# A change to a kernel

A Trainium2 kernel in raw Bass. Each change is traced through the code before it is run; then its result is given, and at the end why.

## The inputs

From the reference program:

~~~python
kernel_name = 'mk_flamingo_gated_d1_seqx_r4_4e5f4d'
~~~

The reference program's inputs, by name, type and shape:

~~~text
x: float32 [8, 256, 512]
ctx_2048: float32 [8, 256, 512]
mask_BxS2_bk0: bool [8, 256]
g_xattn: float32 [1]
g_ffn: float32 [1]
L0_ffn_w_router: float32 [8, 512]
L0_ffn_w_gate: float32 [8, 192, 512]
L0_ffn_w_up: float32 [8, 192, 512]
L0_ffn_w_down: float32 [8, 512, 192]
~~~

## The kernel

This version passes the check below. Parts that the changes do not touch are left out, as marked.

~~~python
import concourse.bass as bass
from concourse import mybir
from concourse.alu_op_type import AluOpType as ALU
from contextlib import ExitStack
B, S, D = 8, 256, 512
T = B * S
E, I = 8, 192
NTK = 16
NT = 39
NTP = 40
KC = 4
DW = 520
ROWS = T + 128
NWG = 24
NU = NWG + 2 * E
NST = 3
EPS = 1e-5
SCALE = float(D) ** -0.5
def flamingo(nc, x, ctxn, ctxt, mask, gates, wr, wgu, wd1, wd2, cst, cstb, out):
    fp32 = mybir.dt.float32
    f32r = mybir.dt.float32r
    bf16 = mybir.dt.bfloat16
    i32 = mybir.dt.int32
    u32 = mybir.dt.uint32
    ACT = mybir.ActivationFunctionType
    AX = mybir.AxisListType
    x2s = nc.dram_tensor("x2s", [ROWS, DW], fp32, kind="Internal").ap()
    ctx = ExitStack()
    with ctx:
        def sb(name, shape, dt=fp32, where=None):
            return (where or ctx).enter_context(nc.sbuf_tensor(name, shape, dt))
        def pb(name):
            return ctx.enter_context(nc.psum_tensor(name, [128, 512], fp32))
        def sem(name):
            return ctx.enter_context(nc.semaphore(name))
# ... lines 36 to 42 left out
        CS = sb("CS", [128, 446])
        ident = CS[:, 0:128]
        io128 = CS[:, 128:256]
        tv = CS[:, 256:272]
        io8 = CS[:, 272:304].rearrange("p (i k e) -> p i k e", i=2, k=2)
# ... lines 48 to 51 left out
        rcol = CS[:, 338:339]
# ... lines 53 to 56 left out
        CB = sb("CB", [128, 264], bf16)
        tri = CB[:, 0:128]
        onesb = CB[:, 128:256]
        idb = CB[0:B, 256:264]
        WR = sb("WR", [128, KC, E])
        MV = sb("MV", [128, 4, 16])
        rs1 = sb("rs1", [128, 16])
        rs2 = sb("rs2", [128, 16])
        mv1 = sb("mv1", [128, 16, 2])
        mv2 = sb("mv2", [128, 16, 2])
        st = sb("st", [128, 2, 6])
        nmx = sb("nmx", [128, 16])
        rsum = sb("rsum", [128, 16])
        rinv = sb("rinv", [128, 16])
        GB = sb("GB", [128, 10])
        comb = sb("comb", [128, 16, E])
        Rn = sb("Rn", [128, 9, 2, E], bf16)
        MS = sb("MS", [128, 8, 2, E], bf16)
        IXI = sb("IXI", [128, NTP], i32)
        EJ = sb("EJ", [128, NTP, E])
        ER = sb("ER", [1, NTP], i32)
        a = ExitStack()
        X = sb("X", [128, 3, 2, D], where=a)
        CT = sb("CT", [128, 2, KC, S], where=a)
        CX = sb("CX", [128, 2, 2, D], where=a)
        XL = sb("XL", [128, D], where=a)
        XLT = sb("XLT", [128, 2, KC, 128], where=a)
        P = sb("P", [128, 2, S], where=a)
        PT = sb("PT", [128, 2, 2, 128], where=a)
        Y2 = sb("Y2", [128, 2, D], where=a)
        Y2T = sb("Y2T", [128, KC, 128], where=a)
        WS = sb("WS", [128, NST, 512], where=a)
        TA = sb("TA", [128, 4, 128], f32r, where=a)
        TB = sb("TB", [128, 4, 128], f32r, where=a)
        Z = Y2[:].rearrange("p i d -> p (i d)")[:, 0:DW]
# ... lines 92 to 98 left out
        L = sb("L", [128, 2, E], where=a)
        mx = sb("mx", [128, 2, 8], where=a)
        ix = sb("ix", [128, 2, 8], u32, where=a)
        ixf = sb("ixf", [128, 2, 2], where=a)
        dd = sb("dd", [128, 2, 1], where=a)
        e2 = sb("e2", [128, 2, 1], where=a)
        den = sb("den", [128, 2, 1], where=a)
        cc = sb("cc", [128, 2, 2], where=a)
        OH = sb("OH", [128, 2, 2, E], where=a)
        pbs = sb("pbs", [128, 2, E], where=a)
        pr = sb("pr", [128, 2, 2, E], where=a)
        sl = sb("sl", [128, 2, 2], where=a)
        Qi = sb("Qi", [128, 2, 2], i32, where=a)
        Qf = sb("Qf", [128, 2, 2], where=a)
        rr = sb("rr", [128, 2, 2], where=a)
# ... lines 114 to 120 left out
        selE = sb("selE", [128, NTP, E], bf16, where=a)
        eq8 = lte[:, 1, :]
        Tsb = sb("Tsb", [128, 128], where=a)
        zz = sb("zz", [128, NTP], where=a)
        a.close()
        b_ = ExitStack()
        NX = 3
        XG = sb("XG", [128, NX, DW], where=b_)
        XTh = sb("XTh", [128, 2, KC, 128], f32r, where=b_)
        XTl = sb("XTl", [128, 2, KC, 128], f32r, where=b_)
        SG = sb("SG", [128, 2, I], where=b_)
        H = sb("H", [128, 2, 256], where=b_)
        HTh = sb("HTh", [128, 2, 2, 128], f32r, where=b_)
        HTl = sb("HTl", [128, 2, 2, 128], f32r, where=b_)
        YT = sb("YT", [128, 3, D], where=b_)
        cj8 = sb("cj8", [128, 2, E], where=b_)
        cj = sb("cj", [128, 4], where=b_)
        b_.close()
        A0, A1, S0, S1, PO, PL, PC, PTB = [pb(n) for n in ("A0", "A1", "S0", "S1", "PO", "PL", "PC", "PTB")]
        SC = [S0, S1]
# ... lines 141 to 145 left out
        s_ws = [sem(f"s_ws{i}") for i in range(NST)]
        s_z = sem("s_z")
        s_zd = sem("s_zd")
        s_d = sem("s_d")
# ... lines 150 to 154 left out
        s_st1 = sem("s_st1")
        s_rs1 = sem("s_rs1")
        s_xl = sem("s_xl")
        s_t1 = sem("s_t1")
        s_xt = sem("s_xt")
        s_sc = sem("s_sc")
        s_mx = sem("s_mx")
# ... lines 162 to 166 left out
        s_st2 = sem("s_st2")
        s_rs2 = sem("s_rs2")
        s_y2 = sem("s_y2")
        s_t2 = sem("s_t2")
# ... lines 171 to 182 left out
        s_wl = sem("s_wl")
        s_so = sem("s_so")
        s_sy = [sem(f"s_sy{i}") for i in range(2)]
# ... lines 186 to 190 left out
        s_ixi = sem("s_ixi")
# ... lines 192 to 209 left out
        block = ctx.enter_context(nc.Block())
        def wunit(u):
            if u < NWG:
                return wgu[u], WGhf[:, 512 * u:512 * u + 512]
            e, second = (u - NWG) // 2, (u - NWG) % 2
            if second:
                return wd2[e], WD2[:, e, :]
            return wd1[e], WD1h[:, e, :]
        def units(s):
            return range(min(NU, 5 * s // 2), min(NU, 5 * (s + 1) // 2))
        STEPS = NTK + 6
        @block.sync
        def _(sp):
            sp.dma_start(CS[:, :], cst).then_inc(s_c, 16)
            sp.dma_start(X[:, 0, :, :], x[0]).then_inc(s_x[0], 16)
            sp.dma_start(mrow[:], mask).then_inc(s_m, 16)
            sp.dma_start(gr[:, :], gates).then_inc(s_m, 16)
            def loadx(b):
                if b >= 3:
                    sp.wait_ge(s_so, 16 * (b - 2))
                sp.dma_start(X[:, b % 3, :, :], x[b]).then_inc(s_x[b % 3], 16)
            def load(b):
                if b >= 2:
                    sp.wait_ge(s_sc, 2 * (b - 1))
                sp.dma_start(CT[:, b % 2, :, :], ctxt[b]).then_inc(s_ct[b % 2], 16)
                if b >= 2:
                    sp.wait_ge(s_pv, 2 * (b - 1))
                sp.dma_start(CX[:, b % 2, :, :], ctxn[b]).then_inc(s_cx[b % 2], 16)
            load(0)
            sp.dma_start(CB[:, :], cstb).then_inc(s_c, 16)
            sp.dma_start(WR[:, :, :], wr).then_inc(s_c, 16)
            loadx(1)
            load(1)
            loadx(2)
            sp.wait_ge(s_z, 1)
            sp.dma_start(x2s[T:ROWS, :], Z).then_inc(s_zd, 16)
            sp.dma_start(out[T:ROWS, :], Z[:, 0:D]).then_inc(s_zd, 16)
            for s in range(STEPS + 2):
                for u in units(s):
                    if u >= NST:
                        sp.wait_ge(s_wl, u - NST + 1)
                    sp.dma_start(WS[:, u % NST, :], wunit(u)[0]).then_inc(s_ws[u % NST], 16)
                t = s - 2
                if 0 <= t < NTK and t % 2 == 1:
                    b = t // 2
                    sp.wait_ge(s_x2, t + 1)
                    sp.dma_start(out[b * S:(b + 1) * S, :].rearrange("(p i) d -> p i d", i=2),
                                 X[:, b % 3, :, :]).then_inc(s_so, 16)
                t = s - 3
                if 0 <= t < NTK:
                    b, i = t // 2, t % 2
                    sp.wait_ge(s_y2, t + 1)
                    sp.dma_start(x2s[b * S:(b + 1) * S, 0:D].rearrange("(p i) d -> p i d", i=2)[:, i, :],
                                 Y2[:, t % 2, :]).then_inc(s_sy[t % 2], 16)
                    if i == 1 and b + 3 < B:
                        loadx(b + 3)
                if s >= 3 and (s - 3) % 2 == 0 and (s - 3) // 2 + 2 < B:
                    load((s - 3) // 2 + 2)
                if s >= 8 and s % 2 == 0 and (s - 8) // 2 < B:
                    b = (s - 8) // 2
                    sp.wait_ge(s_cb, b + 1)
                    sp.dma_start(x2s[b * S:(b + 1) * S, D:DW].rearrange("(p i) d -> p i d", i=2),
                                 comb[:, 2 * b:2 * b + 2, :]).then_inc(s_scb, 16)
        @block.gpsimd
        def _(pool):
# ... lines 275 to 277 left out
            def settle():
                if last[0]:
                    pool.wait_ge(*last[0])
            def rstd(mv, k, rs, s_in, s_out):
                last[0] = (s_out, k + 1)
                pool.wait_ge(s_in, k + 1)
                pool.tensor_tensor(out=rs[:, k:k + 1], in0=mv[:, k, 1:2], in1=mhalf, op=ALU.pow).then_inc(s_out, 1)
            def lo(u):
                pool.wait_ge(s_wh, u + 1)
                hi = wunit(u)[1]
                p = slice(0, 128)
                if u < NWG:
                    dst = WGlf[:, 512 * u:512 * u + 512]
                elif (u - NWG) % 2 == 0:
                    dst = WD1l[:, (u - NWG) // 2, :]
                else:
                    p = slice(64, 128)
                    dst = hi
                    settle()
                pool.tensor_tensor(out=dst[p], in0=WS[p, u % NST, :], in1=hi[p].bitcast(fp32),
                                   op=ALU.subtract).then_inc(s_wl, 1)
                last[0] = (s_wl, u + 1)
                if p.start:
                    settle()
            rstd(mv1, 0, rs1, s_st1, s_rs1)
            for s in range(STEPS):
                us = list(units(s))
                if s + 1 < NTK:
                    rstd(mv1, s + 1, rs1, s_st1, s_rs1)
                if us:
                    lo(us[0])
                if 0 <= s - 2 < NTK:
                    rstd(mv2, s - 2, rs2, s_st2, s_rs2)
                for u in us[1:]:
                    lo(u)
            pool.wait_ge(s_ixi, 1)
            pool.wait_ge(s_zd, 32)
            pool.wait_ge(s_sy[0], 16 * 8)
            pool.wait_ge(s_sy[1], 16 * 8)
            pool.wait_ge(s_scb, 16 * 8)
            pool.wait_ge(s_so, 16 * 8)
            def gather(j):
                if j >= NX:
                    pool.wait_ge(s_tx, j - NX + 1)
                    pool.wait_ge(s_cj, j - NX + 1)
                pool.indirect_dma_start(out=XG[:, j % NX, :], out_offset=None, in_=x2s,
                                        in_offset=bass.IndirectOffsetOnAxis(ap=IXI[:, j:j + 1], axis=0))\
                    .then_inc(s_g[j % NX], 16)
            for j in range(NX):
                gather(j)
            for j in range(NT):
# ... lines 329 to 334 left out
                if j + NX < NT:
                    gather(j + NX)
            pool.wait_ge(s_add, 16 * NT)
        @block.scalar
        def _(act):
            act.wait_ge(s_m, 32)
            act.activation(gt[:, :], gr[:, :], ACT.Tanh).then_inc(s_gt, 1)
            def ev1(k):
                act.wait_ge(s_t1, k + 1)
                if k >= 2:
                    act.wait_ge(s_sc, k - 1)
                act.activation(XLT[:, k % 2, :, :], A0[:, :].rearrange("p (k c) -> p k c", k=KC), ACT.Copy)\
                    .then_inc(s_xt, 1)
            def exp(k):
                act.wait_ge(s_mx, k + 1)
                if k >= 2:
                    act.wait_ge(s_tp, k - 1)
                act.activation(P[:, k % 2, :], SC[k % 2][:, 0:S], ACT.Exp, bias=nmx[:, k:k + 1], scale=SCALE,
                               accum_out=rsum[:, k:k + 1]).then_inc(s_ex, 1)
            def evp(k):
                act.wait_ge(s_tp, k + 1)
                if k >= 2:
                    act.wait_ge(s_pv, k - 1)
                act.activation(PT[:, k % 2, :, :], SC[k % 2][:, 256:512].rearrange("p (k c) -> p k c", k=2),
                               ACT.Copy).then_inc(s_pt, 1)
            def ev2(k):
                act.wait_ge(s_t2, k + 1)
                if k >= 1:
                    act.wait_ge(s_rt, k)
                act.activation(Y2T[:, :, :], A1[:, :].rearrange("p (k c) -> p k c", k=KC), ACT.Copy)\
                    .then_inc(s_y2t, 1)
            def hi(u):
                act.wait_ge(s_ws[u % NST], 16 * (u // NST + 1))
                act.activation(wunit(u)[1], WS[:, u % NST, :], ACT.Copy).then_inc(s_wh, 1)
            for s in range(STEPS):
                us = list(units(s))
                if 0 <= s - 2 < NTK:
                    evp(s - 2)
                if s < NTK:
                    ev1(s)
                if us:
                    hi(us[0])
                if 0 <= s - 1 < NTK:
                    exp(s - 1)
                for u in us[1:]:
                    hi(u)
                if 0 <= s - 3 < NTK:
                    ev2(s - 3)
                if s >= 6 and s % 2 == 0 and (s - 6) // 2 < B:
                    b = (s - 6) // 2
                    act.wait_ge(s_dd, b + 1)
                    if b:
                        act.wait_ge(s_cb, b)
                    act.activation(e2[:, :, :], dd[:, :, :], ACT.Exp).then_inc(s_e2, 1)
            act.wait_ge(s_ejp, 1)
            act.activation(EJ[:, :, :], PL[:, 0:NTP * E].rearrange("p (j e) -> p j e", e=E), ACT.Copy)\
                .then_inc(s_ej, 1)
            def xhi(j):
                act.wait_ge(s_tx, j + 1)
                if j >= 2:
                    act.wait_ge(s_gu, j - 1)
                act.activation(XTh[:, j % 2, :, :], (A0, A1)[j % 2][:, :].rearrange("p (k c) -> p k c", k=KC),
                               ACT.Copy).then_inc(s_xh, 1)
            def silu(j):
                act.wait_ge(s_gu, j + 1)
                if j >= 2:
                    act.wait_ge(s_h, j - 1)
                act.activation(SG[:, j % 2, :], SC[j % 2][:, 0:I], ACT.Silu).then_inc(s_sg, 1)
            def hhi(j):
                act.wait_ge(s_th, j + 1)
                if j >= 2:
                    act.wait_ge(s_dn, j - 1)
                act.activation(HTh[:, j % 2, :, :], (PC, PTB)[j % 2][:, 0:256].rearrange("p (k c) -> p k c", k=2),
                               ACT.Copy).then_inc(s_hh, 1)
            def yev(j):
                act.wait_ge(s_dn, j + 1)
                act.wait_ge(s_cj, j + 1)
                if j >= 3:
                    act.wait_ge(s_add, 16 * (j - 2))
                act.activation(YT[:, j % 3, :], (PO, PL)[j % 2][:, :], ACT.Copy, scale=cj[:, j % 4:j % 4 + 1])\
                    .then_inc(s_y, 1)
            xhi(0)
            for j in range(NT + 1):
                if j + 1 < NT:
                    xhi(j + 1)
                if j < NT:
                    silu(j)
                if j >= 1:
                    yev(j - 1)
                if j < NT:
                    hhi(j)
        @block.vector
        def _(dve):
            chain = [0]
            def link(ins):
                chain[0] += 1
                ins.then_inc(s_d, 1)
                dve.wait_ge(s_d, chain[0])
            link(dve.memset(Rn[:, 0, 0, :], 0.0))
            link(dve.memset(gv[:, :], 0.0))
            dve.wait_ge(s_c, 48)
            dve.wait_ge(s_m, 32)
            def stats(src, mv, k, s_out):
                link(dve.bn_stats(st[:, k % 2, :], src))
                link(dve.bn_aggr(mv[:, k, :], st[:, k % 2, :]))
                dve.tensor_scalar(mv[:, k, 1:2], mv[:, k, 1:2], EPS, None, ALU.add).then_inc(s_out, 1)
            def st1(k):
                if k % 2 == 0:
                    dve.wait_ge(s_x[(k // 2) % 3], 16 * (k // 6 + 1))
                stats(X[:, (k // 2) % 3, k % 2, :], mv1, k, s_st1)
            def xln(k):
                dve.wait_ge(s_rs1, k + 1)
                if k:
                    dve.wait_ge(s_t1, k)
                dve.tensor_scalar(XL[:, :], X[:, (k // 2) % 3, k % 2, :], mv1[:, k, 0:1], rs1[:, k:k + 1],
                                  ALU.subtract, ALU.mult).then_inc(s_xl, 1)
            def rowmax(k):
                dve.wait_ge(s_sc, k + 1)
                link(dve.reduce_max(nmx[:, k:k + 1], SC[k % 2][:, 0:S], AX.X))
                dve.tensor_scalar(nmx[:, k:k + 1], nmx[:, k:k + 1], -SCALE, None, ALU.mult).then_inc(s_mx, 1)
            def x2(k):
                dve.wait_ge(s_ex, k + 1)
                link(dve.reciprocal(rinv[:, k:k + 1], rsum[:, k:k + 1]))
                link(dve.tensor_tensor(rinv[:, k:k + 1], rinv[:, k:k + 1], GB[:, k // 2:k // 2 + 1], ALU.mult))
                dve.wait_ge(s_pv, k + 1)
                xt = X[:, (k // 2) % 3, k % 2, :]
                dve.scalar_tensor_tensor(out=xt, in0=PO[:, :], scalar=rinv[:, k:k + 1], in1=xt,
                                         op0=ALU.mult, op1=ALU.add).then_inc(s_x2, 1)
                dve.wait_ge(s_x2, k + 1)
                stats(xt, mv2, k, s_st2)
            def x2ln(k):
                dve.wait_ge(s_rs2, k + 1)
                if k == 0:
                    dve.wait_ge(s_zd, 32)
                if k >= 2:
                    dve.wait_ge(s_t2, k - 1)
                    dve.wait_ge(s_sy[k % 2], 16 * (k // 2))
                dve.tensor_scalar(Y2[:, k % 2, :], X[:, (k // 2) % 3, k % 2, :], mv2[:, k, 0:1], rs2[:, k:k + 1],
                                  ALU.subtract, ALU.mult).then_inc(s_y2, 1)
            def route1(b):
                dve.wait_ge(s_rt, 2 * b + 2)
                dve.tensor_copy(L[:, :, :], PL[:, 0:16].rearrange("p (i e) -> p i e", i=2)).then_inc(s_lc, 1)
                dve.wait_ge(s_lc, b + 1)
                for i in range(2):
                    link(dve.max(out=mx[:, i, :], in_=L[:, i, :]))
                for i in range(2):
                    link(dve.max_index(out=ix[:, i, :], in_max=mx[:, i, :], in_values=L[:, i, :]))
                if b:
                    dve.wait_ge(s_e2, b)
                dve.tensor_tensor(dd[:, :, :], mx[:, :, 1:2], mx[:, :, 0:1], ALU.subtract).then_inc(s_dd, 1)
                link(dve.tensor_copy(ixf[:, :, :], ix[:, :, 0:2]))
                link(dve.tensor_tensor(OH[:, :, :, :], io8, ixf[:, :, :].unsqueeze(3).to_broadcast([128, 2, 2, E]),
                                       ALU.is_equal))
                link(dve.tensor_tensor(MS[:, b, :, :], OH[:, :, 0, :], OH[:, :, 1, :], ALU.add))
                if b:
                    link(dve.tensor_tensor(Rn[:, b, 0, :], Rn[:, b - 1, 1, :], MS[:, b - 1, 1, :], ALU.add))
                dve.tensor_tensor(Rn[:, b, 1, :], Rn[:, b, 0, :], MS[:, b, 0, :], ALU.add).then_inc(s_ms, 1)
                dve.wait_ge(s_ms, b + 1)
                if b == B - 1:
                    dve.tensor_tensor(Rn[:, B, 0, :], Rn[:, b, 1, :], MS[:, b, 1, :], ALU.add).then_inc(s_ms, 1)
            def route2(b):
                dve.wait_ge(s_cum, b + 1)
                dve.tensor_tensor(pbs[:, :, :], PC[:, 0:16].rearrange("p (i e) -> p i e", i=2), eb16, ALU.add)\
                    .then_inc(s_cr, 1)
                dve.wait_ge(s_cr, b + 1)
                link(dve.tensor_tensor(pr[:, :, :, :], OH[:, :, :, :],
                                       pbs[:, :, :].unsqueeze(2).to_broadcast([128, 2, 2, E]), ALU.mult))
                link(dve.reduce_sum(sl[:, :, :], pr[:, :, :, :], AX.X))
                link(dve.tensor_scalar(Qi[:, :, :], sl[:, :, :], 1.0 / 128, -0.49609375, ALU.mult, ALU.add))
                link(dve.tensor_copy(Qf[:, :, :], Qi[:, :, :]))
                link(dve.scalar_tensor_tensor(out=rr[:, :, :], in0=Qf[:, :, :], scalar=-128.0, in1=sl[:, :, :],
                                              op0=ALU.mult, op1=ALU.add))
                if b:
                    dve.wait_ge(s_tab, b)
                for i in range(2):
                    for k in range(2):
                        n = 2 * i + k
                        dve.tensor_scalar(TA[:, n, :], io128, Qf[:, i, k:k + 1], None, ALU.is_equal)
                        last = dve.tensor_scalar(TB[:, n, :], io128, rr[:, i, k:k + 1],
                                                 tv[:, 2 * b + i:2 * b + i + 1], ALU.is_equal, ALU.mult)
                last.then_inc(s_oh, 1)
                dve.wait_ge(s_e2, b + 1)
                link(dve.tensor_scalar(den[:, :, :], e2[:, :, :], 1.0, None, ALU.add))
                link(dve.reciprocal(cc[:, :, 0:1], den[:, :, :]))
                link(dve.tensor_tensor(cc[:, :, 1:2], cc[:, :, 0:1], e2[:, :, :], ALU.mult))
                link(dve.tensor_scalar(cc[:, :, :], cc[:, :, :], GB[:, 8:9], None, ALU.mult))
                link(dve.tensor_tensor(pr[:, :, :, :], OH[:, :, :, :],
                                       cc[:, :, :].unsqueeze(3).to_broadcast([128, 2, 2, E]), ALU.mult))
                dve.tensor_tensor(comb[:, 2 * b:2 * b + 2, :], pr[:, :, 0, :], pr[:, :, 1, :], ALU.add)\
                    .then_inc(s_cb, 1)
                dve.wait_ge(s_cb, b + 1)
            st1(0)
            link(dve.tensor_scalar(mbf, mrow[:, :], 1e30, -1e30, ALU.mult, ALU.add))
            link(dve.tensor_reduce(va[:, :], mrow[:, :], AX.X, ALU.max))
            dve.tensor_scalar(mb[:, :], mbf, va[:, 0:1], None, ALU.mult).then_inc(s_mb, 1)
            dve.wait_ge(s_gt, 1)
            link(dve.tensor_scalar(gv[:, 0:8], ident[0:B, 0:B], va[:, 0:1], gt[:, 0:1], ALU.mult, ALU.mult))
            dve.tensor_scalar(gv[:, 8:9], ident[0:B, 0:1], gt[:, 1:2], None, ALU.mult).then_inc(s_gv, 1)
            xln(0)
            dve.wait_ge(s_gb, 1)
            dve.tensor_copy(GB[:, :], PC[:, 0:10]).then_inc(s_gbc, 1)
            dve.wait_ge(s_gbc, 1)
            for s in range(STEPS):
                if 0 <= s - 3 < NTK:
                    x2ln(s - 3)
                if s + 1 < NTK:
                    st1(s + 1)
                if 0 <= s - 1 < NTK:
                    rowmax(s - 1)
                if s + 1 < NTK:
                    xln(s + 1)
                if s >= 6 and s % 2 == 0 and (s - 6) // 2 < B:
                    route1((s - 6) // 2)
                if s >= 7 and s % 2 == 1 and (s - 7) // 2 < B:
                    route2((s - 7) // 2)
                if 0 <= s - 2 < NTK:
                    x2(s - 2)
            dve.wait_ge(s_cnt, 1)
            link(dve.tensor_scalar(nti[:, :], PC[:, 0:8], 1.0 / 128, 0.49609375, ALU.mult, ALU.add))
            link(dve.tensor_copy(ntf[:, :], nti[:, :]))
# ... lines 555 to 562 left out
            dve.tensor_tensor(selE[:, :, :], sel[:, :].unsqueeze(2).to_broadcast([128, NTP, E]),
                              eq8.unsqueeze(1).to_broadcast([128, NTP, E]), ALU.mult).then_inc(s_sel, 1)
            dve.wait_ge(s_ixp, 1)
            link(dve.tensor_scalar(zz[:, :], PC[:, 0:NTP], 0.0, rcol, ALU.is_equal, ALU.mult))
            dve.scalar_tensor_tensor(out=IXI[:, :], in0=PC[:, 0:NTP], scalar=float(T), in1=zz[:, :],
                                     op0=ALU.add, op1=ALU.add).then_inc(s_ixi, 1)
            dve.wait_ge(s_erp, 1)
            dve.tensor_copy(ER[:, :], PO[0:1, 0:NTP]).then_inc(s_er, 1)
            dve.wait_ge(s_ej, 1)
            def xlo(j):
                dve.wait_ge(s_xh, j + 1)
                dve.tensor_tensor(XTl[:, j % 2, :, :], (A0, A1)[j % 2][:, :].rearrange("p (k c) -> p k c", k=KC),
                                  XTh[:, j % 2, :, :].bitcast(fp32), ALU.subtract).then_inc(s_xlo, 1)
            def mul(j):
                dve.wait_ge(s_sg, j + 1)
                if j >= 2:
                    dve.wait_ge(s_th, j - 1)
                dve.tensor_tensor(H[:, j % 2, 0:I], SG[:, j % 2, :], SC[j % 2][:, I:2 * I], ALU.mult)
                dve.tensor_tensor(H[:, j % 2, I:256], SG[:, j % 2, 128:I], SC[j % 2][:, I + 128:2 * I], ALU.mult)\
                    .then_inc(s_h, 1)
            def hlo(j):
                dve.wait_ge(s_hh, j + 1)
                dve.tensor_tensor(HTl[:, j % 2, :, :],
                                  (PC, PTB)[j % 2][:, 0:256].rearrange("p (k c) -> p k c", k=2),
                                  HTh[:, j % 2, :, :].bitcast(fp32), ALU.subtract).then_inc(s_hl, 1)
            def coef(j):
                if j >= 4:
                    dve.wait_ge(s_y, j - 3)
                link(dve.tensor_tensor(cj8[:, j % 2, :], XG[:, j % NX, D:DW], EJ[:, j, :], ALU.mult))
                dve.reduce_sum(cj[:, j % 4:j % 4 + 1], cj8[:, j % 2, :], AX.X).then_inc(s_cj, 1)
            xlo(0)
            for j in range(NT):
                if j + 1 < NT:
                    xlo(j + 1)
                dve.wait_ge(s_g[j % NX], 16 * (j // NX + 1))
                coef(j)
                mul(j)
                hlo(j)
        @block.tensor
        def _(pe):
# ... lines 603 to 605 left out
            def t1(k):
                pe.wait_ge(s_xl, k + 1)
                if k:
                    pe.wait_ge(s_xt, k)
                for c in range(KC):
                    m = pe.transpose(A0[:, 128 * c:128 * c + 128], XL[:, 128 * c:128 * c + 128], ident)
                m.then_inc(s_t1, 1)
            def tp(k):
                pe.wait_ge(s_ex, k + 1)
                for c in range(2):
                    m = pe.transpose(SC[k % 2][:, 256 + 128 * c:384 + 128 * c],
                                     P[:, k % 2, 128 * c:128 * c + 128], ident)
                m.then_inc(s_tp, 1)
# ... lines 619 to 638 left out
            def t2(k):
                pe.wait_ge(s_y2, k + 1)
                if k:
                    pe.wait_ge(s_y2t, k)
                for c in range(KC):
                    m = pe.transpose(A1[:, 128 * c:128 * c + 128], Y2[:, k % 2, 128 * c:128 * c + 128], ident)
                m.then_inc(s_t2, 1)
            def rt(k):
                pe.wait_ge(s_y2t, k + 1)
                b, i = k // 2, k % 2
                if i == 0 and b:
                    pe.wait_ge(s_lc, b)
                for c in range(KC):
                    m = pe.matmul(PL[:, 8 * i:8 * i + 8], Y2T[:, c, :], WR[:, c, :], start=(c == 0), stop=(c == KC - 1))
                m.then_inc(s_rt, 1)
            def cum(b):
                pe.wait_ge(s_ms, b + 1)
                if b:
                    pe.wait_ge(s_cr, b)
                o = PC[:, 0:16]
                pe.matmul(o, tri, MS[:, b, :, :].rearrange("p i e -> p (i e)"), start=True, stop=False)
                pe.matmul(o, onesb, Rn[:, b, :, :].rearrange("p i e -> p (i e)"), start=False, stop=True)\
                    .then_inc(s_cum, 1)
            def tab(b):
                pe.wait_ge(s_oh, b + 1)
                for n in range(4):
                    m = pe.matmul(PTB[:, 0:128], TA[:, n, :], TB[:, n, :], start=(b == 0 and n == 0),
                                  stop=(b == B - 1 and n == 3))
                m.then_inc(s_tab, 1)
# ... lines 668 to 692 left out
            pe.matmul(PC[:, 0:NTP], Tsb[:, :], sel[:, :], start=True, stop=True).then_inc(s_ixp, 1)
            pe.matmul(PO[0:1, 0:NTP], eq, sel[:, :], start=True, stop=True).then_inc(s_erp, 1)
            pe.wait_ge(s_sel, 2)
            pe.matmul(PL[:, 0:NTP * E], onesb, selE[:, :, :].rearrange("p j e -> p (j e)"), start=True, stop=True)\
                .then_inc(s_ejp, 1)
            pe.wait_ge(s_er, 1)
            pe.wait_ge(s_wl, NU)
            pe.wait_ge(s_ixi, 1)
            def tx(j):
                pe.wait_ge(s_g[j % NX], 16 * (j // NX + 1))
                if j >= 2:
                    pe.wait_ge(s_xlo, j - 1)
                for c in range(KC):
                    m = pe.transpose((A0, A1)[j % 2][:, 128 * c:128 * c + 128],
                                     XG[:, j % NX, 128 * c:128 * c + 128], ident)
                m.then_inc(s_tx, 1)
            def gu(j, e):
                if j >= 2:
                    pe.wait_ge(s_h, j - 1)
                o = SC[j % 2][:, 0:2 * I]
                pe.wait_ge(s_xh, j + 1)
                for c in range(KC):
                    pe.matmul(o, XTh[:, j % 2, c, :], WGh[:, bass.ds(e, 1), c, :], start=(c == 0), stop=False)
                    pe.matmul(o, XTh[:, j % 2, c, :], WGl[:, bass.ds(e, 1), c, :], start=False, stop=False)
                pe.wait_ge(s_xlo, j + 1)
                for c in range(KC):
                    m = pe.matmul(o, XTl[:, j % 2, c, :], WGh[:, bass.ds(e, 1), c, :], start=False, stop=(c == KC - 1))
                m.then_inc(s_gu, 1)
            def th(j):
                pe.wait_ge(s_h, j + 1)
                if j >= 2:
                    pe.wait_ge(s_hl, j - 1)
                o = (PC, PTB)[j % 2]
                for c in range(2):
                    m = pe.transpose(o[:, 128 * c:128 * c + 128], H[:, j % 2, 128 * c:128 * c + 128], ident)
                m.then_inc(s_th, 1)
            def down(j, e):
                o = (PO, PL)[j % 2][:, :]
                if j >= 2:
                    pe.wait_ge(s_y, j - 1)
                elif j == 1:
                    pe.wait_ge(s_ej, 1)
                pe.wait_ge(s_hh, j + 1)
                pe.matmul(o, HTh[:, j % 2, 0, :], WD1h[:, bass.ds(e, 1), :], start=True, stop=False)
                pe.matmul(o, HTh[:, j % 2, 0, :], WD1l[:, bass.ds(e, 1), :], start=False, stop=False)
                pe.matmul(o, HTh[:, j % 2, 1, :], WD2[:, bass.ds(e, 1), :], start=False, stop=False)
                pe.wait_ge(s_hl, j + 1)
                pe.matmul(o, HTl[:, j % 2, 0, :], WD1h[:, bass.ds(e, 1), :], start=False, stop=False)
                pe.matmul(o, HTl[0:64, j % 2, 1, :], WD2[0:64, bass.ds(e, 1), :], start=False, stop=True)\
                    .then_inc(s_dn, 1)
            tx(0)
            prev = None
            for j in range(NT + 1):
                if j + 1 < NT:
                    tx(j + 1)
                if j < NT:
                    e = pe.value_load(ER[0:1, j:j + 1], min_val=0, max_val=E - 1)
                    gu(j, e)
                if j >= 1:
                    down(j - 1, prev)
                if j < NT:
                    th(j)
                    prev = e
def _consts():
# ... lines 757 to 763 left out
    c[:, 272:304] = np.tile(np.arange(8), 4)[None, :]
    c[:, 304:320] = np.tile(np.arange(8) * 2048, 2)[None, :]
# ... lines 766 to 774 left out
def kernel(**inputs):
# ... lines 776 to 804 left out
    for name, v in arrays.items():
        feed[f"in_{name}"] = v
        args.append(nc.dram_tensor(f"in_{name}", v.shape, mybir.dt.from_np(v.dtype), kind="ExternalInput").ap())
    args.append(nc.dram_tensor("out_0", (ROWS, D), mybir.dt.float32, kind="ExternalOutput").ap())
# ... lines 809 to 812 left out
~~~

## The check

Each version is built for the chip and then run in the instruction-level simulator with its race detector on. The run must end, and the outputs must be finite and agree with the reference within bounds. A version can fail by a data race, a semaphore race, a deadlock, NaN or inf, wrong values, a read of memory that it has not written, or a refusal by the build. The simulator fills memory that was never written with NaN and refuses most reads of bytes that still belong to an earlier tile.

## Change 1, to the kernel above

~~~diff
--- before.py
+++ after.py
@@ -13,7 +13,7 @@
 ROWS = T + 128
 NWG = 24
 NU = NWG + 2 * E
-NST = 3
+NST = 4
 EPS = 1e-5
 SCALE = float(D) ** -0.5
 def flamingo(nc, x, ctxn, ctxt, mask, gates, wr, wgu, wd1, wd2, cst, cstb, out):
@@ -59,9 +59,10 @@
         onesb = CB[:, 128:256]
         idb = CB[0:B, 256:264]
         WR = sb("WR", [128, KC, E])
-        MV = sb("MV", [128, 4, 16])
         rs1 = sb("rs1", [128, 16])
         rs2 = sb("rs2", [128, 16])
+        nb1 = sb("nb1", [128, 16])
+        nb2 = sb("nb2", [128, 16])
         mv1 = sb("mv1", [128, 16, 2])
         mv2 = sb("mv2", [128, 16, 2])
         st = sb("st", [128, 2, 6])
@@ -73,7 +74,6 @@
         Rn = sb("Rn", [128, 9, 2, E], bf16)
         MS = sb("MS", [128, 8, 2, E], bf16)
         IXI = sb("IXI", [128, NTP], i32)
-        EJ = sb("EJ", [128, NTP, E])
         ER = sb("ER", [1, NTP], i32)
         a = ExitStack()
         X = sb("X", [128, 3, 2, D], where=a)
@@ -121,10 +121,10 @@
         selE = sb("selE", [128, NTP, E], bf16, where=a)
         eq8 = lte[:, 1, :]
         Tsb = sb("Tsb", [128, 128], where=a)
-        zz = sb("zz", [128, NTP], where=a)
+        zz = P[:, 0, 0:NTP]
         a.close()
         b_ = ExitStack()
-        NX = 3
+        NX = 6
         XG = sb("XG", [128, NX, DW], where=b_)
         XTh = sb("XTh", [128, 2, KC, 128], f32r, where=b_)
         XTl = sb("XTl", [128, 2, KC, 128], f32r, where=b_)
@@ -133,6 +133,7 @@
         HTh = sb("HTh", [128, 2, 2, 128], f32r, where=b_)
         HTl = sb("HTl", [128, 2, 2, 128], f32r, where=b_)
         YT = sb("YT", [128, 3, D], where=b_)
+        EJ = sb("EJ", [128, NTP, E], where=b_)
         cj8 = sb("cj8", [128, 2, E], where=b_)
         cj = sb("cj", [128, 4], where=b_)
         b_.close()
@@ -155,6 +156,8 @@
         s_st1 = sem("s_st1")
         s_rs1 = sem("s_rs1")
         s_xl = sem("s_xl")
+        s_nb1 = sem("s_nb1")
+        s_nb2 = sem("s_nb2")
         s_t1 = sem("s_t1")
         s_xt = sem("s_xt")
         s_sc = sem("s_sc")
@@ -216,7 +219,7 @@
                 return wd2[e], WD2[:, e, :]
             return wd1[e], WD1h[:, e, :]
         def units(s):
-            return range(min(NU, 5 * s // 2), min(NU, 5 * (s + 1) // 2))
+            return range(min(NU, max(0, 5 * s // 2)), min(NU, max(0, 5 * (s + 1) // 2)))
         STEPS = NTK + 6
         @block.sync
         def _(sp):
@@ -244,11 +247,7 @@
             sp.wait_ge(s_z, 1)
             sp.dma_start(x2s[T:ROWS, :], Z).then_inc(s_zd, 16)
             sp.dma_start(out[T:ROWS, :], Z[:, 0:D]).then_inc(s_zd, 16)
-            for s in range(STEPS + 2):
-                for u in units(s):
-                    if u >= NST:
-                        sp.wait_ge(s_wl, u - NST + 1)
-                    sp.dma_start(WS[:, u % NST, :], wunit(u)[0]).then_inc(s_ws[u % NST], 16)
+            for s in range(STEPS):
                 t = s - 2
                 if 0 <= t < NTK and t % 2 == 1:
                     b = t // 2
@@ -301,14 +300,14 @@
                     settle()
             rstd(mv1, 0, rs1, s_st1, s_rs1)
             for s in range(STEPS):
-                us = list(units(s))
+                us = list(units(s - 1))
                 if s + 1 < NTK:
                     rstd(mv1, s + 1, rs1, s_st1, s_rs1)
-                if us:
-                    lo(us[0])
+                for u in us[:2]:
+                    lo(u)
                 if 0 <= s - 2 < NTK:
                     rstd(mv2, s - 2, rs2, s_st2, s_rs2)
-                for u in us[1:]:
+                for u in us[2:]:
                     lo(u)
             pool.wait_ge(s_ixi, 1)
             pool.wait_ge(s_zd, 32)
@@ -363,23 +362,50 @@
                     act.wait_ge(s_rt, k)
                 act.activation(Y2T[:, :, :], A1[:, :].rearrange("p (k c) -> p k c", k=KC), ACT.Copy)\
                     .then_inc(s_y2t, 1)
+            def xln(k):
+                act.wait_ge(s_nb1, k + 1)
+                if k:
+                    act.wait_ge(s_t1, k)
+                act.activation(XL[:, :], X[:, (k // 2) % 3, k % 2, :], ACT.Identity, bias=nb1[:, k:k + 1],
+                               scale=rs1[:, k:k + 1]).then_inc(s_xl, 1)
+            def x2ln(k):
+                act.wait_ge(s_nb2, k + 1)
+                if k == 0:
+                    act.wait_ge(s_zd, 32)
+                if k >= 2:
+                    act.wait_ge(s_t2, k - 1)
+                    act.wait_ge(s_sy[k % 2], 16 * (k // 2))
+                act.activation(Y2[:, k % 2, :], X[:, (k // 2) % 3, k % 2, :], ACT.Identity, bias=nb2[:, k:k + 1],
+                               scale=rs2[:, k:k + 1]).then_inc(s_y2, 1)
+            def load_w(u):
+                if u < NU:
+                    if u >= NST:
+                        act.wait_ge(s_wl, u - NST + 1)
+                    act.dma_start(WS[:, u % NST, :], wunit(u)[0]).then_inc(s_ws[u % NST], 16)
             def hi(u):
                 act.wait_ge(s_ws[u % NST], 16 * (u // NST + 1))
                 act.activation(wunit(u)[1], WS[:, u % NST, :], ACT.Copy).then_inc(s_wh, 1)
+            for u in range(NST):
+                load_w(u)
+            xln(0)
             for s in range(STEPS):
                 us = list(units(s))
+                if 0 <= s - 3 < NTK:
+                    x2ln(s - 3)
                 if 0 <= s - 2 < NTK:
                     evp(s - 2)
                 if s < NTK:
                     ev1(s)
-                if us:
-                    hi(us[0])
+                if s + 1 < NTK:
+                    xln(s + 1)
                 if 0 <= s - 1 < NTK:
                     exp(s - 1)
-                for u in us[1:]:
+                for u in us:
                     hi(u)
                 if 0 <= s - 3 < NTK:
                     ev2(s - 3)
+                for u in units(s - 1):
+                    load_w(u + NST)
                 if s >= 6 and s % 2 == 0 and (s - 6) // 2 < B:
                     b = (s - 6) // 2
                     act.wait_ge(s_dd, b + 1)
@@ -415,10 +441,10 @@
                     .then_inc(s_y, 1)
             xhi(0)
             for j in range(NT + 1):
+                if j < NT:
+                    silu(j)
                 if j + 1 < NT:
                     xhi(j + 1)
-                if j < NT:
-                    silu(j)
                 if j >= 1:
                     yev(j - 1)
                 if j < NT:
@@ -434,121 +460,184 @@
             link(dve.memset(gv[:, :], 0.0))
             dve.wait_ge(s_c, 48)
             dve.wait_ge(s_m, 32)
+            def mark(ins):
+                chain[0] += 1
+                ins.then_inc(s_d, 1)
+                return chain[0]
+            def need(n):
+                dve.wait_ge(s_d, n)
             def stats(src, mv, k, s_out):
-                link(dve.bn_stats(st[:, k % 2, :], src))
-                link(dve.bn_aggr(mv[:, k, :], st[:, k % 2, :]))
+                n = mark(dve.bn_stats(st[:, k % 2, :], src))
+                yield
+                need(n)
+                n = mark(dve.bn_aggr(mv[:, k, :], st[:, k % 2, :]))
+                yield
+                need(n)
                 dve.tensor_scalar(mv[:, k, 1:2], mv[:, k, 1:2], EPS, None, ALU.add).then_inc(s_out, 1)
+                yield
             def st1(k):
                 if k % 2 == 0:
                     dve.wait_ge(s_x[(k // 2) % 3], 16 * (k // 6 + 1))
-                stats(X[:, (k // 2) % 3, k % 2, :], mv1, k, s_st1)
-            def xln(k):
-                dve.wait_ge(s_rs1, k + 1)
-                if k:
-                    dve.wait_ge(s_t1, k)
-                dve.tensor_scalar(XL[:, :], X[:, (k // 2) % 3, k % 2, :], mv1[:, k, 0:1], rs1[:, k:k + 1],
-                                  ALU.subtract, ALU.mult).then_inc(s_xl, 1)
+                yield from stats(X[:, (k // 2) % 3, k % 2, :], mv1, k, s_st1)
+            def nbias(mv, rs, nb, k, s_in, s_out):
+                dve.wait_ge(s_in, k + 1)
+                dve.tensor_scalar(nb[:, k:k + 1], mv[:, k, 0:1], rs[:, k:k + 1], -1.0, ALU.mult, ALU.mult)\
+                    .then_inc(s_out, 1)
+                yield
             def rowmax(k):
                 dve.wait_ge(s_sc, k + 1)
-                link(dve.reduce_max(nmx[:, k:k + 1], SC[k % 2][:, 0:S], AX.X))
+                n = mark(dve.reduce_max(nmx[:, k:k + 1], SC[k % 2][:, 0:S], AX.X))
+                yield
+                need(n)
                 dve.tensor_scalar(nmx[:, k:k + 1], nmx[:, k:k + 1], -SCALE, None, ALU.mult).then_inc(s_mx, 1)
+                yield
             def x2(k):
                 dve.wait_ge(s_ex, k + 1)
-                link(dve.reciprocal(rinv[:, k:k + 1], rsum[:, k:k + 1]))
-                link(dve.tensor_tensor(rinv[:, k:k + 1], rinv[:, k:k + 1], GB[:, k // 2:k // 2 + 1], ALU.mult))
+                n = mark(dve.reciprocal(rinv[:, k:k + 1], rsum[:, k:k + 1]))
+                yield
+                need(n)
+                n = mark(dve.tensor_tensor(rinv[:, k:k + 1], rinv[:, k:k + 1], GB[:, k // 2:k // 2 + 1], ALU.mult))
+                yield
+                need(n)
                 dve.wait_ge(s_pv, k + 1)
                 xt = X[:, (k // 2) % 3, k % 2, :]
                 dve.scalar_tensor_tensor(out=xt, in0=PO[:, :], scalar=rinv[:, k:k + 1], in1=xt,
                                          op0=ALU.mult, op1=ALU.add).then_inc(s_x2, 1)
+                yield
                 dve.wait_ge(s_x2, k + 1)
-                stats(xt, mv2, k, s_st2)
-            def x2ln(k):
-                dve.wait_ge(s_rs2, k + 1)
-                if k == 0:
-                    dve.wait_ge(s_zd, 32)
-                if k >= 2:
-                    dve.wait_ge(s_t2, k - 1)
-                    dve.wait_ge(s_sy[k % 2], 16 * (k // 2))
-                dve.tensor_scalar(Y2[:, k % 2, :], X[:, (k // 2) % 3, k % 2, :], mv2[:, k, 0:1], rs2[:, k:k + 1],
-                                  ALU.subtract, ALU.mult).then_inc(s_y2, 1)
+                yield from stats(xt, mv2, k, s_st2)
             def route1(b):
                 dve.wait_ge(s_rt, 2 * b + 2)
                 dve.tensor_copy(L[:, :, :], PL[:, 0:16].rearrange("p (i e) -> p i e", i=2)).then_inc(s_lc, 1)
+                yield
                 dve.wait_ge(s_lc, b + 1)
                 for i in range(2):
-                    link(dve.max(out=mx[:, i, :], in_=L[:, i, :]))
+                    n = mark(dve.max(out=mx[:, i, :], in_=L[:, i, :]))
+                    yield
+                need(n)
                 for i in range(2):
-                    link(dve.max_index(out=ix[:, i, :], in_max=mx[:, i, :], in_values=L[:, i, :]))
+                    n = mark(dve.max_index(out=ix[:, i, :], in_max=mx[:, i, :], in_values=L[:, i, :]))
+                    yield
                 if b:
                     dve.wait_ge(s_e2, b)
                 dve.tensor_tensor(dd[:, :, :], mx[:, :, 1:2], mx[:, :, 0:1], ALU.subtract).then_inc(s_dd, 1)
-                link(dve.tensor_copy(ixf[:, :, :], ix[:, :, 0:2]))
-                link(dve.tensor_tensor(OH[:, :, :, :], io8, ixf[:, :, :].unsqueeze(3).to_broadcast([128, 2, 2, E]),
-                                       ALU.is_equal))
-                link(dve.tensor_tensor(MS[:, b, :, :], OH[:, :, 0, :], OH[:, :, 1, :], ALU.add))
+                yield
+                need(n)
+                n = mark(dve.tensor_copy(ixf[:, :, :], ix[:, :, 0:2]))
+                yield
+                need(n)
+                n = mark(dve.tensor_tensor(OH[:, :, :, :], io8,
+                                           ixf[:, :, :].unsqueeze(3).to_broadcast([128, 2, 2, E]), ALU.is_equal))
+                yield
+                need(n)
+                n = mark(dve.tensor_tensor(MS[:, b, :, :], OH[:, :, 0, :], OH[:, :, 1, :], ALU.add))
+                yield
                 if b:
-                    link(dve.tensor_tensor(Rn[:, b, 0, :], Rn[:, b - 1, 1, :], MS[:, b - 1, 1, :], ALU.add))
+                    n = mark(dve.tensor_tensor(Rn[:, b, 0, :], Rn[:, b - 1, 1, :], MS[:, b - 1, 1, :], ALU.add))
+                    yield
+                need(n)
                 dve.tensor_tensor(Rn[:, b, 1, :], Rn[:, b, 0, :], MS[:, b, 0, :], ALU.add).then_inc(s_ms, 1)
+                yield
                 dve.wait_ge(s_ms, b + 1)
                 if b == B - 1:
                     dve.tensor_tensor(Rn[:, B, 0, :], Rn[:, b, 1, :], MS[:, b, 1, :], ALU.add).then_inc(s_ms, 1)
+                    yield
             def route2(b):
                 dve.wait_ge(s_cum, b + 1)
                 dve.tensor_tensor(pbs[:, :, :], PC[:, 0:16].rearrange("p (i e) -> p i e", i=2), eb16, ALU.add)\
                     .then_inc(s_cr, 1)
+                yield
                 dve.wait_ge(s_cr, b + 1)
-                link(dve.tensor_tensor(pr[:, :, :, :], OH[:, :, :, :],
-                                       pbs[:, :, :].unsqueeze(2).to_broadcast([128, 2, 2, E]), ALU.mult))
-                link(dve.reduce_sum(sl[:, :, :], pr[:, :, :, :], AX.X))
-                link(dve.tensor_scalar(Qi[:, :, :], sl[:, :, :], 1.0 / 128, -0.49609375, ALU.mult, ALU.add))
-                link(dve.tensor_copy(Qf[:, :, :], Qi[:, :, :]))
-                link(dve.scalar_tensor_tensor(out=rr[:, :, :], in0=Qf[:, :, :], scalar=-128.0, in1=sl[:, :, :],
-                                              op0=ALU.mult, op1=ALU.add))
+                n = mark(dve.tensor_tensor(pr[:, :, :, :], OH[:, :, :, :],
+                                           pbs[:, :, :].unsqueeze(2).to_broadcast([128, 2, 2, E]), ALU.mult))
+                yield
+                need(n)
+                n = mark(dve.reduce_sum(sl[:, :, :], pr[:, :, :, :], AX.X))
+                yield
+                need(n)
+                n = mark(dve.tensor_scalar(Qi[:, :, :], sl[:, :, :], 1.0 / 128, -0.49609375, ALU.mult, ALU.add))
+                yield
+                need(n)
+                n = mark(dve.tensor_copy(Qf[:, :, :], Qi[:, :, :]))
+                yield
+                need(n)
+                n = mark(dve.scalar_tensor_tensor(out=rr[:, :, :], in0=Qf[:, :, :], scalar=-128.0, in1=sl[:, :, :],
+                                                  op0=ALU.mult, op1=ALU.add))
+                yield
                 if b:
                     dve.wait_ge(s_tab, b)
                 for i in range(2):
                     for k in range(2):
-                        n = 2 * i + k
-                        dve.tensor_scalar(TA[:, n, :], io128, Qf[:, i, k:k + 1], None, ALU.is_equal)
-                        last = dve.tensor_scalar(TB[:, n, :], io128, rr[:, i, k:k + 1],
+                        dve.tensor_scalar(TA[:, 2 * i + k, :], io128, Qf[:, i, k:k + 1], None, ALU.is_equal)
+                        yield
+                need(n)
+                for i in range(2):
+                    for k in range(2):
+                        last = dve.tensor_scalar(TB[:, 2 * i + k, :], io128, rr[:, i, k:k + 1],
                                                  tv[:, 2 * b + i:2 * b + i + 1], ALU.is_equal, ALU.mult)
+                        if 2 * i + k < 3:
+                            yield
                 last.then_inc(s_oh, 1)
+                yield
                 dve.wait_ge(s_e2, b + 1)
-                link(dve.tensor_scalar(den[:, :, :], e2[:, :, :], 1.0, None, ALU.add))
-                link(dve.reciprocal(cc[:, :, 0:1], den[:, :, :]))
-                link(dve.tensor_tensor(cc[:, :, 1:2], cc[:, :, 0:1], e2[:, :, :], ALU.mult))
-                link(dve.tensor_scalar(cc[:, :, :], cc[:, :, :], GB[:, 8:9], None, ALU.mult))
-                link(dve.tensor_tensor(pr[:, :, :, :], OH[:, :, :, :],
-                                       cc[:, :, :].unsqueeze(3).to_broadcast([128, 2, 2, E]), ALU.mult))
+                n = mark(dve.tensor_scalar(den[:, :, :], e2[:, :, :], 1.0, None, ALU.add))
+                yield
+                need(n)
+                n = mark(dve.reciprocal(cc[:, :, 0:1], den[:, :, :]))
+                yield
+                need(n)
+                n = mark(dve.tensor_tensor(cc[:, :, 1:2], cc[:, :, 0:1], e2[:, :, :], ALU.mult))
+                yield
+                need(n)
+                n = mark(dve.tensor_scalar(cc[:, :, :], cc[:, :, :], GB[:, 8:9], None, ALU.mult))
+                yield
+                need(n)
+                n = mark(dve.tensor_tensor(pr[:, :, :, :], OH[:, :, :, :],
+                                           cc[:, :, :].unsqueeze(3).to_broadcast([128, 2, 2, E]), ALU.mult))
+                yield
+                need(n)
                 dve.tensor_tensor(comb[:, 2 * b:2 * b + 2, :], pr[:, :, 0, :], pr[:, :, 1, :], ALU.add)\
                     .then_inc(s_cb, 1)
+                yield
                 dve.wait_ge(s_cb, b + 1)
-            st1(0)
+            def queue(*parts):
+                for p in parts:
+                    yield from p
+            def weave(main, side):
+                for _ in main:
+                    next(side, None)
+                for _ in side:
+                    pass
+            for _ in st1(0):
+                pass
             link(dve.tensor_scalar(mbf, mrow[:, :], 1e30, -1e30, ALU.mult, ALU.add))
             link(dve.tensor_reduce(va[:, :], mrow[:, :], AX.X, ALU.max))
             dve.tensor_scalar(mb[:, :], mbf, va[:, 0:1], None, ALU.mult).then_inc(s_mb, 1)
             dve.wait_ge(s_gt, 1)
             link(dve.tensor_scalar(gv[:, 0:8], ident[0:B, 0:B], va[:, 0:1], gt[:, 0:1], ALU.mult, ALU.mult))
             dve.tensor_scalar(gv[:, 8:9], ident[0:B, 0:1], gt[:, 1:2], None, ALU.mult).then_inc(s_gv, 1)
-            xln(0)
+            for _ in nbias(mv1, rs1, nb1, 0, s_rs1, s_nb1):
+                pass
             dve.wait_ge(s_gb, 1)
             dve.tensor_copy(GB[:, :], PC[:, 0:10]).then_inc(s_gbc, 1)
             dve.wait_ge(s_gbc, 1)
             for s in range(STEPS):
+                main, side = [], []
                 if 0 <= s - 3 < NTK:
-                    x2ln(s - 3)
+                    main.append(nbias(mv2, rs2, nb2, s - 3, s_rs2, s_nb2))
                 if s + 1 < NTK:
-                    st1(s + 1)
+                    main.append(st1(s + 1))
                 if 0 <= s - 1 < NTK:
-                    rowmax(s - 1)
+                    main.append(rowmax(s - 1))
                 if s + 1 < NTK:
-                    xln(s + 1)
+                    main.append(nbias(mv1, rs1, nb1, s + 1, s_rs1, s_nb1))
+                if 0 <= s - 2 < NTK:
+                    main.append(x2(s - 2))
                 if s >= 6 and s % 2 == 0 and (s - 6) // 2 < B:
-                    route1((s - 6) // 2)
+                    side.append(route1((s - 6) // 2))
                 if s >= 7 and s % 2 == 1 and (s - 7) // 2 < B:
-                    route2((s - 7) // 2)
-                if 0 <= s - 2 < NTK:
-                    x2(s - 2)
+                    side.append(route2((s - 7) // 2))
+                weave(queue(*main), queue(*side))
             dve.wait_ge(s_cnt, 1)
             link(dve.tensor_scalar(nti[:, :], PC[:, 0:8], 1.0 / 128, 0.49609375, ALU.mult, ALU.add))
             link(dve.tensor_copy(ntf[:, :], nti[:, :]))
@@ -563,8 +652,8 @@
             dve.tensor_tensor(selE[:, :, :], sel[:, :].unsqueeze(2).to_broadcast([128, NTP, E]),
                               eq8.unsqueeze(1).to_broadcast([128, NTP, E]), ALU.mult).then_inc(s_sel, 1)
             dve.wait_ge(s_ixp, 1)
-            link(dve.tensor_scalar(zz[:, :], PC[:, 0:NTP], 0.0, rcol, ALU.is_equal, ALU.mult))
-            dve.scalar_tensor_tensor(out=IXI[:, :], in0=PC[:, 0:NTP], scalar=float(T), in1=zz[:, :],
+            link(dve.tensor_scalar(zz, PC[:, 0:NTP], 0.0, rcol, ALU.is_equal, ALU.mult))
+            dve.scalar_tensor_tensor(out=IXI[:, :], in0=PC[:, 0:NTP], scalar=float(T), in1=zz,
                                      op0=ALU.add, op1=ALU.add).then_inc(s_ixi, 1)
             dve.wait_ge(s_erp, 1)
             dve.tensor_copy(ER[:, :], PO[0:1, 0:NTP]).then_inc(s_er, 1)
@@ -592,11 +681,11 @@
                 dve.reduce_sum(cj[:, j % 4:j % 4 + 1], cj8[:, j % 2, :], AX.X).then_inc(s_cj, 1)
             xlo(0)
             for j in range(NT):
+                mul(j)
                 if j + 1 < NT:
                     xlo(j + 1)
                 dve.wait_ge(s_g[j % NX], 16 * (j // NX + 1))
                 coef(j)
-                mul(j)
                 hlo(j)
         @block.tensor
         def _(pe):
@@ -743,11 +832,11 @@
             tx(0)
             prev = None
             for j in range(NT + 1):
-                if j + 1 < NT:
-                    tx(j + 1)
                 if j < NT:
                     e = pe.value_load(ER[0:1, j:j + 1], min_val=0, max_val=E - 1)
                     gu(j, e)
+                if j + 1 < NT:
+                    tx(j + 1)
                 if j >= 1:
                     down(j - 1, prev)
                 if j < NT:
~~~

### Trace

1. Hunks in order.
- `NST` 3→4: `WS` grows to 4 slots, `s_ws` to 4 semaphores.
- `MV` goes; `nb1`, `nb2` [128,16] and `s_nb1`, `s_nb2` arrive.
- `EJ` moves from `ctx` to `b_`; `zz` becomes `P[:, 0, 0:NTP]`; `NX` 3→6, so `XG` has 6 slots.
- `units(s)` clamps negative arguments.
- SP: weight loads leave; the loop shrinks from `range(STEPS + 2)` to `range(STEPS)`.
- Pool: `lo` runs over `units(s - 1)`, two before `rstd(mv2…)`, the rest after.
- ACT: gains `xln`, `x2ln`, `load_w`; new order in the step loop; `silu` before `xhi`.
- DVE: helpers become generators, woven main/side; `nbias` replaces the two normalisations; `mul` moves before `xlo`.
- PE: `gu` before `tx`.

2. Normalisation on ACT. It computes `func(scale*in + bias)`, so `Identity` with `scale=rs1[:, k]` and `bias=nb1[:, k]`, where nb = mean·rs·(−1), gives (x − mean)·rs. `nb1[:, k]` is written by DVE with `.then_inc(s_out, 1)` and ACT waits `s_nb1 >= k+1`. `rs1` comes from Pool, and DVE waited on `s_rs1` before incrementing `s_nb1`, so it is covered through that chain. The [128,1] operands are in SBUF and legal for the engine. `XL` reuse: `act.wait_ge(s_t1, k)`. `Y2` reuse: `s_t2 >= k-1` and `s_sy[k % 2] >= 16*(k//2)`, plus `s_zd >= 32` at k=0 for the alias `Z`. These are closed.

3. DVE weaving. Does `need(n)` still cover its producer when main and side both count on `s_d`? `mark` numbers instructions in emission order on one queue that the Trainium skill calls strict FIFO for VectorE, and each `n` is local to its generator. In `route1`, both `max` results are covered by `need(n)` of the second; `dd` reads only `mx`, and the following `need(n)` covers `ix`. In `route2`, `Qf` is covered by the `need(n)` before `rr`, and `TB` waits for `rr`. `last.then_inc(s_oh, 1)` attaches before the fourth yield. No missing link appears.

4. Weight units, by hand. `units(s)` is `range(5*s//2, 5*(s+1)//2)`, capped at 40:
- units(-1): max(0, -3)=0 to max(0, 0)=0, empty.
- units(0): 0 to 2, {0,1}.
- units(1): 2 to 5, {2,3,4}.
- units(2): 5 to 7, {5,6}.
- units(3): 7 to 10, {7,8,9}.

5. Who loads each unit now? SP issues none. The only issuer is ACT's `load_w`: first `for u in range(NST): load_w(u)` gives units 0,1,2,3 into slots 0..3, one DMA each, so each `s_ws[i]` reaches 16. Inside the loop, `for u in units(s - 1): load_w(u + NST)` stands after `for u in us: hi(u)` and after `ev2`.

6. Step s=0 on ACT: `us`={0,1}. `ev1(0)`, `xln(1)`, then `hi(0)` waits `s_ws[0] >= 16` and `hi(1)` waits `s_ws[1] >= 16`; both are met. Then units(-1) is empty, so no load is issued.

7. Step s=1 on ACT: `us`={2,3,4}. `hi(2)` waits `s_ws[2] >= 16`, met. `hi(3)` waits `s_ws[3] >= 16`, met. `hi(4)` waits `s_ws[4 % 4]` at `16 * (4 // 4 + 1)`, which is `s_ws[0] >= 32`. Only unit 0 has been loaded into slot 0, so the value is 16.

8. Can another instruction supply the missing 16? Unit 4 is loaded by `load_w(4)`, reached from u=0 in units(0), which is iterated at s=1 after the `hi` loop. It lies behind `hi(4)` on the same instruction stream. ACT waits for a DMA that only ACT itself would issue later. The old SP loop, which could run ahead of ACT on its own stream, is removed. ACT's code for this phase is fully printed, as is SP's. So ACT stops at step 1 on every schedule.

9. What follows from the stop: `ev2`, `x2ln` and every later `exp` never issue. DVE at s=2 has `x2(0)`; `exp(0)` stands before `hi` at s=1, so it can issue, but the `evp(0)` of s=2 cannot. DVE then waits on `s_pv` without end, and SP, Pool and PE follow. A steady-state trip shows the same shortage: at s=3, units(3)={7,8,9}, while loads issued through the end of s=2 would reach only 4+4=8, so `hi(9)` would also precede its load.

10. SP loop end. The store of `comb` runs for s even from 8 with b=(s-8)//2 < 8, so b=7 needs s=22. STEPS is 16+6=22 and `range(STEPS)` ends at 21. Seven stores give `s_scb`=112, while Pool waits for `16 * 8`=128. This is a second hang, met only much later.

11. `EJ` and `zz`. In `a`: X 12288, CT 8192, CX 8192, XL 2048, XLT 4096 put `P` at 34816, so `zz` is 34816..34976. In `b_`: XG 12480, XTh 4096, XTl 4096, SG 1536, H 2048, HTh 2048, HTl 2048, YT 6144 put `EJ` at 34496..35776. The two overlap, if both scopes start at one base. ACT writes `EJ` after `s_ejp`, which follows `s_sel >= 2`; DVE increments that with `selE`, ahead of `zz`. Nothing on ACT waits on `s_ixi`, so the `EJ` write is not ordered against the `zz` write and read. That would be a data race, but it stands after ACT's step loop, which is never finished.

12. Remaining places. `WS` slot reuse: `act.wait_ge(s_wl, u - NST + 1)` means `lo(u-4)` is done, and `lo` itself waits `s_wh`, so both readers are through. Main loop: `gu(j)` waits `s_xh` and `s_xlo` for j, whose transposes come from `tx(j)` one trip earlier or from `tx(0)`; `silu(j)` before `xhi(j+1)` needs only `gu(j)`. `mul(j)` needs `s_sg`, and `xlo(j)` was emitted one trip before. This order closes. PE's `score` and `pv` are left out and no finding depends on their inner lines.

13. Weighing. Three faults stand: the ACT self-wait at step 1, the unordered `EJ`/`zz` overlap, and the missing eighth `comb` store. The first is independent of timing and is met at `hi(4)`, before the code of the other two is reached. The forecast is a hang with ACT waiting for `s_ws[0] >= 32`.

Verdict before the run: it deadlocks (chance of passing: 2 in 100).

### Result

The version deadlocked.

~~~text
DeadlockException: Deadlock detected!
simulate(): machine quiescent with 30 timeline(s) still parked — deadlock:
  core 0 I-1751: parked on SemWait { wait: SyncWait { sync_type: semaphore, id: 133, ant_name: Some("s_pv"), wait_mode: sem_ge_imm, wait_value: Some(1), wait_reg: None }, receive_overhead_ns: 7 }
  core 0 I-184: parked on SemWait { wait: SyncWait { sync_type: semaphore, id: 135, ant_name: Some("s_st2"), wait_mode: sem_ge_imm, wait_value: Some(1), wait_reg: None }, receive_overhead_ns: 35 }
[cut]
~~~

## Trying a fix

Step 8 found it: the cut message shows `s_pv` at 1 (DVE) and `s_st2` at 1 (Pool) parked behind ACT's `hi(4)`. One load must precede the `hi` loop. Steps 10 and 11 found the missing eighth `comb` store and unordered `EJ`/`zz`; both are mended too.

~~~diff
--- before.py
+++ after.py
@@ -248,5 +248,5 @@
             sp.dma_start(x2s[T:ROWS, :], Z).then_inc(s_zd, 16)
             sp.dma_start(out[T:ROWS, :], Z[:, 0:D]).then_inc(s_zd, 16)
-            for s in range(STEPS):
+            for s in range(STEPS + 1):
                 t = s - 2
                 if 0 <= t < NTK and t % 2 == 1:
@@ -401,9 +401,11 @@
                 if 0 <= s - 1 < NTK:
                     exp(s - 1)
+                for u in units(s - 1)[:1]:
+                    load_w(u + NST)
                 for u in us:
                     hi(u)
                 if 0 <= s - 3 < NTK:
                     ev2(s - 3)
-                for u in units(s - 1):
+                for u in units(s - 1)[1:]:
                     load_w(u + NST)
                 if s >= 6 and s % 2 == 0 and (s - 6) // 2 < B:
@@ -414,4 +416,5 @@
                     act.activation(e2[:, :, :], dd[:, :, :], ACT.Exp).then_inc(s_e2, 1)
             act.wait_ge(s_ejp, 1)
+            act.wait_ge(s_ixi, 1)
             act.activation(EJ[:, :, :], PL[:, 0:NTP * E].rearrange("p (j e) -> p j e", e=E), ACT.Copy)\
                 .then_inc(s_ej, 1)
~~~

Two steps span five units against four slots, so exactly one load is missing. Its wait needs only Pool's first `lo` of the step, reachable after `x2ln(s - 3)` and `xln(s + 1)`. No SBUF is added. SP reaches s=22, giving `s_scb` 128, and `s_ixi` precedes the `EJ` write without a cycle. The left-out PE order against the woven DVE waits remains the main risk, a moderate one. Chance of passing: 77 in 100.

The patched version passed the check.

The passing run confirms the repaired load order. The `range(STEPS + 1)` and `s_ixi` hunks were not tested alone, so their need rests on the code and not on a run, and the patched version was not run on a chip. The patch cures the fault: the loads stay on ACT. It gives up two overlaps: ACT waits for one `lo` before the `hi` loop, and the `EJ` write waits for `s_ixi`. `zz` could instead move into `P[:, 1, :]`, clear of `EJ`.

## Why change 1 failed

The rule comes from the code: an engine cannot pass a wait whose count needs an increment from an instruction that it issues only after that wait. Before the change, SP issued the weight loads on its own stream, so ACT's wait never stood ahead of the load that it counted. The Trainium skill's page on debugging hangs lists unsatisfiable semaphore waits as a cause, so a chip would hang too (not run).

The trace in hindsight. The forecast was right. Step 7 decided it, with step 8. Step 9's wait on `s_pv` is in the message.

Step 12 is false in "needs only `gu(j)`": `silu` also has `act.wait_ge(s_h, j - 1)` for j >= 2. The conclusion there is unharmed.

The failing run does not reach steps 10 and 11. Recounted, step 10 holds: the eighth store needs s=22, which `range(STEPS + 1)` in the patched version reaches. Step 11's bytes hold too, assuming both scopes start at one base; the patched version adds `act.wait_ge(s_ixi, 1)`. Neither fault was seen in a run.

To carry over. When loads move onto the engine that consumes them, check on every trip, from the first, that each load is issued before that engine's wait on it, since the prefetch depth (4 here) may fall short of the units consumed (5 by the end of s=1).
